# A change to a kernel

A Trainium2 kernel in raw Bass. Each change is traced through the code before it is run; then its result is given, and at the end why.

## The inputs

From the reference program:

~~~python
kernel_name = 'mk_gnn_ffn_d1_gnn_r32_df2a62'
~~~

The reference program's inputs, by name, type and shape:

~~~text
x: float32 [3125, 256]
src: int32 [50000]
dst: int32 [50000]
edge_type_3: int32 [50000]
L0_gnn_Win: float32 [256, 256]
L0_gnn_b_in: float32 [256]
L0_gnn_Wq: float32 [3, 256, 256]
L0_gnn_bq: float32 [3, 256]
L0_gnn_Wk: float32 [3, 256, 256]
L0_gnn_bk: float32 [3, 256]
L0_gnn_Wv: float32 [3, 256, 256]
L0_gnn_bv: float32 [3, 256]
L0_gnn_Eemb: float32 [3, 3, 256]
L0_gnn_Wo: float32 [3, 256, 256]
L0_gnn_bo: float32 [3, 256]
L0_gnn_ln_g: float32 [3, 256]
L0_gnn_ln_b: float32 [3, 256]
L0_gnn_W1: float32 [256, 256]
L0_gnn_b1: float32 [256]
L0_gnn_W2: float32 [256, 256]
L0_gnn_b2: float32 [256]
L0_ffn_Wr: float32 [256, 8]
L0_ffn_br: float32 [8]
L0_ffn_ln_g: float32 [8, 256]
L0_ffn_ln_b: float32 [8, 256]
L0_ffn_W1: float32 [8, 256, 1024]
L0_ffn_b1: float32 [8, 1024]
L0_ffn_W2: float32 [8, 1024, 256]
L0_ffn_b2: float32 [8, 256]
~~~

## The kernel

This version passes the check below. Parts that the changes do not touch are left out, as marked.

~~~python
from collections import namedtuple
from contextlib import ExitStack
import numpy as np
import concourse.bass as bass
from concourse import mybir
ALU = mybir.AluOpType
ACT = mybir.ActivationFunctionType
AX = mybir.AxisListType
F32 = mybir.dt.float32
BF16 = mybir.dt.bfloat16
I32 = mybir.dt.int32
ds = bass.ds
P = 128
N, D, H, DH, E, L = 3125, 256, 4, 64, 50000, 3
NT = -(-N // P)
NP = NT * P
G = 5
NG = NT // G
W = 16
NW = NP // W
EC = -(-E // P)
EF = E // P
ER = E - EF * P
CH = 13
NCH = EF // CH
UB = 4
TURN = 4
# ... lines 28 to 33 stand in the diff
EPS = 1e-5
X = 8
HID = 1024
HC = HID // P
# ... lines 38 to 41 left out
assert NT % G == 0 and EF % (2 * CH) == 0 and ET >= (E + -(-N // W) * (P - 1)) // P
KN = 2 * G + 1
NOB = -(-(ET // TG) // 8)
# ... lines 45 to 48 left out
def build(nc, A, out):
    ctx = ExitStack()
    with ctx:
        def sb(name, shape, dt=F32):
            return ctx.enter_context(nc.sbuf_tensor(name, shape, dt))
# ... lines 54 to 58 left out
        kv_d = dram("kv_d", [NP, 2 * D])
        rec_d = dram("rec_d", [P * ET, 2], I32)
        wid_d = dram("wid_d", [P * 5], I32)
        ident = sb("ident", [P, P])
# ... lines 63 to 65 left out
        iotab = sb("iotab", [P, NW], BF16)
        tileid = sb("tileid", [P, 5])
        maskc = sb("maskc", [P, TG, D], BF16)
# ... lines 69 to 71 left out
        n_kv, n_qa, n_oh = TURN * UB * 2 * D, NW * W * H, ET * W // 2
        o_qa, o_oh = n_kv, n_kv + n_qa
        o_cnt = o_oh + 2 * n_oh
        arena = sb("arena", [P, o_cnt + NT * P])
# ... lines 76 to 91 stand in the diff
        early_b = early.bitcast(BF16)
        n_lo, n_code, n_win = 2 * CH * P, 2 * CH * NT * TYPES, 2 * CH * NW
        oh_lo = early_b[:, 0:n_lo].rearrange("p (b k n) -> p b k n", b=2, k=CH)
        oh_code = early_b[:, n_lo:n_lo + n_code].rearrange("p (b k n) -> p b k n", b=2, k=CH)
# ... lines 96 to 98 left out
        idx_in = early[:, at_f + 3 * EC:at_f + 6 * EC].bitcast(I32).rearrange("p (a c) -> p a c", a=3)
        sorting = arena[:, o_oh:o_oh + 4 * EC].bitcast(I32)
# ... lines 101 to 105 left out
        wt_i = sb("wt_i", [P, 2, NW], I32)
        wt_f = sb("wt_f", [P, NW])
        wt_end = sb("wt_end", [P, NW])
# ... lines 109 to 113 left out
        wid = sb("wid", [1, ET], I32)
# ... lines 115 to 121 left out
        rec = sb("rec", [P, ET, 2], I32)
        onehot = arena[:, o_oh:o_oh + n_oh].bitcast(BF16).rearrange("p (t s) -> p t s", s=W)
        ohT = arena[:, o_oh + n_oh:o_cnt].bitcast(BF16).rearrange("p (t n) -> p t n", n=P)
# ... lines 125 to 183 left out
        eid = sb("eid", [1, 64], I32)
        tokl = sb("tokl", [P, MT], I32)
        tok_s = sb("tok_s", [P, 2], I32)
        wcol = sb("wcol", [P, G, 2])
        yidx = sb("yidx", [P, G, 2], I32)
        x1_d = dram("x1_d", [NP, D])
        xn_d = dram("xn_d", [NP, D])
        tok_d = dram("tok_d", [P * MT, 1], I32)
        eid_d = dram("eid_d", [P], I32)
        y_d = dram("y_d", [P * MT, D])
        bank = [ctx.enter_context(nc.psum_tensor(f"bank{i}", [P, 512], F32)) for i in range(8)]
        bank_b = [b[:, :].bitcast(BF16) for b in bank]
        names = ("const_landed idx_landed start_ready spare fields_ready ohlo_ready ohcode_ready hist_used "
                 "hist_done hist_copied wincnt_done base_ready ohwin_ready rank_ready rank_read "
                 "slot_ready rec_blank rec_filled wid_ready wid_stored wid_landed rec_landed onehot_ready "
                 "ranks_all code_copied oht_done oht_copied cnt_done cnt_copied chain_s chain_r slot_copied "
                 " chain_in mean_ready std_ready x0_ready xT_done xT_ready proj_done hout_ready "
# ... lines 201 to 207 stand in the diff
                 "m_idx m_xT_done m_xe_ready m_h_done m_h_ready m_y_done m_y_ready "
                 "c_idx c_part c_out").split()
        S = namedtuple("Semaphores", names)(*[sem(n) for n in names])
        rows_landed = [sem(f"rows_landed{j}") for j in range(G)]
        rows_stored = [sem(f"rows_stored{j}") for j in range(G)]
        gathered = [sem(f"gathered{k}") for k in range(TURN * UB)]
# ... lines 214 to 218 left out
        consts = [(w_in[:, :, :], A.win), (b_in[:, :], A.b_in), (ident[:, :], A.c_ident), (identb[:, :], A.c_identb),
                  (below[:, :], A.c_below), (notbelow[:, :], A.c_notbelow), (selq, A.c_selq),
                  (iotab[:, :], A.c_iota), (tileid[:, :], A.c_tileid), (maskc[:, :, :], A.c_mask),
# ... lines 222 to 225 left out
        late = [(wf1, A.wf1), (wf2, A.wf2), (bf2, A.bf2), (scan0, A.c_scan0), (w2r, A.w2)]
        layer_weights = [(wq[:, :, :], A.wq), (bq[:, :], A.bq), (wkv[:, :, :], A.wkv), (bkv[:, :], A.bkv),
                         (wo[:, :, :], A.wo), (eeT[:, :, :], A.eeT), (bo4[:, :], A.bo4), (lng[:, :], A.lng), (lnb[:, :], A.lnb)]
        def hold(eng, s, value):
            eng.wait_ge(s, value)
            eng.sem_inc(S.spare, 1)
# ... lines 232 to 236 left out
        def _(sp):
# ... lines 238 to 241 left out
            sp.dma_start(rec_d.rearrange("(p t) x -> p t x", p=P), rec[:, :, :]).then_inc(S.rec_filled, 16)
# ... lines 243 to 257 left out
            sp.dma_start(wid[:, :], wid_d[0:ET].rearrange("(a t) -> a t", a=1)).then_inc(S.wid_landed, 16)
# ... lines 259 to 267 left out
            def q_stores(l, i):
                for j in range(G):
                    n = i * G + j
                    hold(sp, S.kvp_ready, l * NT + n + 3)
                    sp.dma_start(kv_d[rows(n), :], kvout[:, j, :]).then_inc(kvo_stored[j], 16)
            def q_phase(l):
                for j in range(G):
                    hold(sp, h_stored[j], (l + 1) * NG * 16 + 16)
                for dst, src in layer_weights:
                    sp.dma_start(dst, src[ds(l, 1)].squeeze(0) if not isinstance(l, int) else src[l]).then_inc(S.wl_landed, 16)
# ... lines 278 to 295 left out
            sp.dma_start(rec[:, :, :], rec_d.rearrange("(p t) x -> p t x", p=P)).then_inc(S.rec_landed, 16)
# ... lines 297 to 302 left out
            sp.wait_ge(S.sums_copied, (L + 1) * NT)
# ... lines 304 to 333 left out
            def w1_load(m, p, r):
                sp.dma_start(w1s[:, p, :], A.pack[ds(sp.snap(sreg[r]), 1)].squeeze(0)).then_inc(m_w1_landed[p], 16)
# ... lines 336 to 338 left out
            def m_turn(i, last):
                if not last:
                    sp.load(sreg, eid[0:1, ds(i * 2 + 2, 2)])
                for p in range(2):
# ... lines 343 to 346 left out
                    sp.dma_start(y_d[ds(m * P, P), :], hout[:, p, :]).then_inc(y_stored[p], 16)
# ... lines 348 to 361 left out
            with nc.sync.Fori(1, NG) as i:
# ... lines 363 to 365 left out
            for j in range(G):
                sp.wait_ge(rows_stored[j], NG * 48 + 32)
        @block.gpsimd
        def _(pool):
# ... lines 370 to 376 stand in the diff
            for j in range(G):
                pool.sem_inc(rows_stored[j], 32)
            for p in range(2):
                pool.sem_inc(y_stored[p], 16)
            for j in range(G):
                pool.sem_inc(h_stored[j], 16)
                pool.sem_inc(kvo_stored[j], 16)
            pool.sem_inc(S.start_ready, 1)
            pool.wait_ge(S.const_landed, 16 * nconst)
            pool.wait_ge(S.fields_ready, 1)
            def one_hot_code(c, b, k0, n):
                hold(pool, S.hist_used, c + 1)
                pool.tensor_copy(code_s[:, b, 0:n], code_f[:, ds(k0, n)]).then_inc(S.code_copied, 1)
# ... lines 390 to 399 left out
            def scatter(c, b, k0, n, r):
                hold(pool, S.slot_ready, c + 1)
                pool.tensor_copy(slot_s[:, b, 0:n], slot_all[:, ds(k0, n)]).then_inc(S.slot_copied, 1)
                pool.tensor_copy(pay_s[:, b, 0:n, :], pay[:, ds(k0, n), :]).then_inc(S.slot_copied, 1)
                hold(pool, S.slot_copied, 2 * c + 2)
                for k in range(n):
                    pool.indirect_dma_start(
                        rec_d, bass.IndirectOffsetOnAxis(slot_s[0:r, b, k:k + 1], 0), pay_s[0:r, b, k, :], None,
# ... lines 408 to 410 left out
            with nc.gpsimd.Fori(1, NCH // 2) as i:
# ... lines 412 to 416 left out
            pool.wait_ge(S.rec_landed, 16)
            def e_phase(l):
                hold(pool, S.sums_copied, (l + 1) * NT)
                pool.memset(acc, 0.0).then_inc(S.sums_zeroed, 1)
# ... lines 421 to 436 stand in the diff
                    for j in range(G):
                        n = i * G + j
                        hold(pool, S.upd_done, l * NT + n + 1)
                        pool.tensor_copy(cnt_s[:, j, :], cntT[:, ds(n, 1), :].squeeze(1)).then_inc(S.cnts_ready, 1)
            with nc.gpsimd.Fori(0, L - 1) as l:
# ... lines 442 to 448 left out
            for t in range(NT):
                r = min(P, N - t * P)
                for k in range(2):
                    pool.indirect_dma_start(
                        tok_d, bass.IndirectOffsetOnAxis(tok_at[0:r, 2, k, t:t + 1], 0), tokid[0:r, t:t + 1], None,
                    ).then_inc(S.tok_scattered, 16)
            pool.wait_ge(S.tokl_landed, 16)
            def m_gather(m, p):
                pool.tensor_copy(tok_s[:, p:p + 1], tokl[:, ds(m, 1)]).then_inc(S.m_idx, 1)
                hold(pool, S.m_idx, m + 1)
                pool.indirect_dma_start(xin[:, p, :], None, xn_d, bass.IndirectOffsetOnAxis(tok_s[:, p:p + 1], 0),
                                        ).then_inc(gathered[G + p], 16)
# ... lines 461 to 468 left out
            with nc.gpsimd.Fori(0, NG) as i:
                hold(pool, S.c_out, i * G + G)
                pool.tensor_copy(yidx[:, :, :], slot2[:, :, ds(i * G, G)].rearrange("p k t -> p t k")).then_inc(S.c_idx, 1)
                pool.tensor_copy(wcol[:, :, :], cols[:, 6:8, ds(i * G, G)].rearrange("p k t -> p t k")).then_inc(S.c_idx, 1)
                hold(pool, S.c_idx, 2 * i + 2)
                for j in range(G):
                    for k in range(2):
                        pool.indirect_dma_start(
                            (zb if k == 0 else xnb)[:, j, :], None, y_d, bass.IndirectOffsetOnAxis(yidx[:, j, k:k + 1], 0),
                        ).then_inc(gathered[j], 16)
        @block.vector
# ... lines 480 to 486 stand in the diff
                ins.then_inc(S.chain_s, 1)
                dve.wait_ge(S.chain_s, cs[0])
            dve.wait_ge(S.idx_landed, 16)
            src, dst, typ = idx_in[:, 0, :], idx_in[:, 1, :], idx_in[:, 2, :]
            link(dve.tensor_scalar(tmp_i, src, 7, None, ALU.arith_shift_right))
            link(dve.scalar_tensor_tensor(out=code_f, in0=tmp_i, scalar=float(TYPES), in1=typ,
                                          op0=ALU.mult, op1=ALU.add))
# ... lines 494 to 497 left out
            link(dve.tensor_scalar(tmp_i, src, W - 1, None, ALU.bitwise_and))
# ... lines 499 to 519 left out
            dve.sem_inc(S.hist_copied, 1)
# ... lines 521 to 527 left out
            dve.tensor_tensor(wt_base[:, 1, :], wt_base[:, 0, :], bank[3][:, 0:NW], ALU.add).then_inc(S.base_ready, 1)
# ... lines 529 to 531 left out
            dve.tensor_scalar(wid_i[:, :], wid_f[:, :], -1.0, None, ALU.add).then_inc(S.wid_ready, 1)
            def slots(c, b, k0, n):
# ... lines 534 to 551 left out
                dve.scalar_tensor_tensor(out=slot_all[:, ds(k0, n)], in0=rank_i[:, 1, 0:n], scalar=float(ET),
                                         in1=rank_i[:, 2, 0:n], op0=ALU.mult, op1=ALU.add).then_inc(S.slot_ready, 1)
# ... lines 554 to 558 left out
            def normalise(src, landed, chain, m, std_ready, dst, done):
# ... lines 560 to 566 left out
                dve.reciprocal(rs[:, :], sd[:, :]).then_inc(chain, 1)
                hold(dve, chain, m * KN + KN)
                for j in range(G):
                    dve.tensor_scalar(dst[:, j, :], src[:, j, :], mv[:, j, 0:1], rs[:, j:j + 1],
                                      ALU.subtract, ALU.mult).then_inc(done, 1)
            with nc.vector.Fori(0, NG) as i:
                normalise(xin, lambda j: hold(dve, rows_landed[j], (i + 1) * 16), S.chain_in, i, S.std_ready, x0, S.x0_ready)
                for j in range(G):
# ... lines 575 to 577 left out
                    dve.tensor_tensor(hout[:, j, :], bank[j][:, 0:D], b_in[:, :], ALU.add).then_inc(S.hout_ready, 1)
            def q_phase(l):
                hold(dve, S.wl_landed, (l + 1) * 16 * NWL)
                dve.tensor_scalar(bq8[:, :], bq[:, :], 1.0 / 8.0, None, ALU.mult).then_inc(S.bias_ready, 1)
                with nc.vector.Fori(0, NG) as i:
                    for j in range(G):
                        n = l * NT + i * G + j
                        hold(dve, S.kvp_done, n + 1)
# ... lines 586 to 638 stand in the diff
                dve.tensor_tensor(eewo[:, :], bank[7][0:TYPES, 0:D], bo4[:, :], ALU.add).then_inc(S.ee_ready, 1)
                with nc.vector.Fori(0, NG) as i:
                    for j in range(G):
                        n = l * NT + i * G + j
                        hold(dve, rows_landed[j], (NG * (2 + 2 * l) + i + 1) * 16)
                        hold(dve, S.upd_done, n + 1 + G)
                        dve.tensor_tensor(x0[:, j, :], bank[j][:, 0:D], xin[:, j, :], ALU.add).then_inc(S.h_u, 1)
                    hold(dve, S.h_u, (l * NG + i + 1) * G + G)
                    normalise(x0, lambda j: None, S.chain_u, l * NG + i, S.std_u, x0, S.x0_u)
                    for j in range(G):
                        n = l * NT + i * G + j
                        dve.wait_ge(S.x0_u, n + 1)
                        dve.tensor_tensor(x0[:, j, :], x0[:, j, :], lng[:, :], ALU.mult).then_inc(S.mean_u, 1)
                    for j in range(G):
                        n = l * NT + i * G + j
                        dve.wait_ge(S.mean_u, n + 1)
                        dve.tensor_tensor(x0[:, j, :], x0[:, j, :], lnb[:, :], ALU.add).then_inc(S.mean_ready, 1)
# ... lines 656 to 661 left out
            dve.wait_ge(S.rec_landed, 16)
            for c in range(4):
                n = ET // 4
                t = rec[:, c * n:(c + 1) * n, 1]
# ... lines 666 to 672 stand in the diff
                e_phase(l)
                u_phase(l)
                q_phase(l + 1)
            e_phase(L - 1)
            u_phase(L - 1)
            dve.wait_ge(S.w2_landed, 16 * len(late))
            with nc.vector.Fori(0, NG) as i:
                normalise(xo, lambda j: hold(dve, rows_landed[j], ROWS_F + (i + 1) * 32), S.chain_f, 3 * i, S.f_std, x0, S.f_x0)
                hold(dve, S.f_x0, (i + 1) * G)
                dve.tensor_tensor(x0, x0, xo, ALU.add).then_inc(S.f_xs, 1)
                hold(dve, S.f_xs, i + 2)
                dve.tensor_tensor(x0, x0, bf2[:, :].unsqueeze(1).to_broadcast([P, G, D]), ALU.add).then_inc(S.chain_y, 1)
                hold(dve, S.chain_y, i + 1)
                for j in range(G):
                    hold(dve, S.f_adj_done, i * G + j + 1)
                    hold(dve, rows_stored[j], (i + 1) * 32)
                    dve.tensor_tensor(hout[:, j, :], bank[j][:, 0:D], x0[:, j, :], ALU.add).then_inc(S.f_x1, 1)
# ... lines 690 to 692 left out
                dve.tensor_tensor(lg[:, ds(i * G, G), :], bank[5][:, 0:G * X].rearrange("p (j e) -> p j e", e=X),
                                  brw[:, :].unsqueeze(1).to_broadcast([P, G, X]), ALU.add).then_inc(S.f_lg_ready, 1)
# ... lines 695 to 707 left out
            dve.tensor_tensor(t1, lg[:, :, :], wide(tot), ALU.subtract).then_inc(S.r_exp, 1)
# ... lines 709 to 736 left out
            dve.sem_inc(S.r_occ, 1)
# ... lines 738 to 756 left out
            dve.scalar_tensor_tensor(out=tok_at[:, 2], in0=tok_at[:, 0], scalar=float(MT), in1=tok_at[:, 1],
                                     op0=ALU.mult, op1=ALU.add).then_inc(S.r_slots, 1)
            with nc.vector.Fori(0, MT // 2) as i:
                for p in range(2):
# ... lines 761 to 763 left out
                    dve.tensor_tensor(hout[:, p, :], bank[5 + p][:, 0:D], w1s[:, p, PACK - D:PACK], ALU.add).then_inc(S.m_y_ready, 1)
            dve.sem_inc(S.c_out, G)
            with nc.vector.Fori(0, NG) as i:
                for j in range(G):
# ... lines 768 to 770 left out
                    dve.scalar_tensor_tensor(out=x0[:, j, :], in0=zb[:, j, :], scalar=wcol[:, j, 0:1], in1=xo[:, j, :],
                                             op0=ALU.mult, op1=ALU.add).then_inc(S.c_part, 1)
                for j in range(G):
# ... lines 774 to 776 left out
                    dve.scalar_tensor_tensor(out=xin[:, j, :], in0=xnb[:, j, :], scalar=wcol[:, j, 1:2], in1=x0[:, j, :],
                                             op0=ALU.mult, op1=ALU.add).then_inc(S.c_out, 1)
        @block.scalar
        def _(act):
            for c in range(7):
                n = min(4, NT - 4 * c)
                act.wait_ge(S.cnt_done, c + 1)
                act.activation(cntT[:, 4 * c:4 * c + n, :], bank[6 + c % 2][0:TYPES, 0:n * P].rearrange("p (t n) -> p t n", n=P),
                               ACT.Copy).then_inc(S.cnt_copied, 1)
            with nc.scalar.Fori(0, NG) as i:
                hold(act, S.chain_in, i * KN + 2 * G)
                act.activation(sd[:, :], mv[:, :, 1], ACT.Sqrt, bias=epsc[:, :]).then_inc(S.std_ready, 1)
                for j in range(G):
                    n = i * G + j
                    hold(act, S.xT_done, n + 1)
                    act.activation(xT[:, j, :, :], bank[j][:, D:2 * D].rearrange("p (c n) -> p c n", n=P),
                                   ACT.Copy).then_inc(S.xT_ready, 1)
            def q_phase(l):
                hold(act, S.bias_ready, l + 1)
                with nc.scalar.Fori(0, NG) as i:
                    for j in range(G):
                        n = l * NT + i * G + j
                        hold(act, S.hT_done, n + 1 + G)
                        act.activation(xT[:, j, :, :], bank[j][:, 0:D].rearrange("p (c n) -> p c n", n=P),
                                       ACT.Copy).then_inc(S.hT_ready, 1)
                    for j in range(G):
                        n = l * NT + i * G + j
                        hold(act, S.q_done, n + 1)
                        for h in range(H):
                            r = (h % 2) * DH
                            ins = act.activation(
                                qt[:, ds((i * G + j) * (P // W), P // W), :].rearrange("p w (s h) -> p w s h", h=H)[:, :, :, h],
                                bank[j][r:r + DH, D + (h // 2) * P:D + (h // 2 + 1) * P].rearrange("p (w s) -> p w s", s=W),
# ... lines 810 to 839 stand in the diff
                    for j in range(G):
                        for r in range(2):
                            ins = act.activation(
                                aggT[r * DH:(r + 1) * DH, j, :, :].rearrange("p c (w s) -> p c w s", s=W),
                                acc[:, ds((i * G + j) * (P // W), P // W), :].rearrange("p w (s c r) -> p c w s r", c=KC, r=2)[:, :, :, :, r],
                                ACT.Copy)
                        ins.then_inc(S.sums_copied, 1)
                    hold(act, S.chain_u, (l * NG + i) * KN + 2 * G)
                    act.activation(sd[:, :], mv[:, :, 1], ACT.Sqrt, bias=epsc[:, :]).then_inc(S.std_u, 1)
            q_phase(0)
            for c in range(NOB):
                act.wait_ge(S.oht_done, c + 1)
# ... lines 852 to 858 stand in the diff
                e_phase(l)
                u_phase(l)
                q_phase(l + 1)
            e_phase(L - 1)
            u_phase(L - 1)
            with nc.scalar.Fori(0, NG) as i:
                def turned(done, off, to, ready):
                    for j in range(G):
                        hold(act, done, i * G + j + 1 + off)
                        act.activation(to[:, j, :, :], bank[j][:, 0:D].rearrange("p (c n) -> p c n", n=P), ACT.Copy).then_inc(ready, 1)
# ... lines 869 to 879 left out
                for j in range(G):
                    hold(act, S.f_zT_done, i * G + j + 1)
                    act.activation(xT[:, j, :, :], bank[j][:, D:2 * D].rearrange("p (c n) -> p c n", n=P), ACT.Copy).then_inc(S.f_zT_ready, 1)
                std(2)
            act.wait_ge(S.r_exp, 1)
            act.activation(small(0), small(1), ACT.Exp).then_inc(S.r_exped, 1)
# ... lines 886 to 911 left out
        def _(pe):
            pe.wait_ge(S.const_landed, 16 * nconst)
            pe.wait_ge(S.start_ready, 1)
            mm = pe.matmul
# ... lines 916 to 946 left out
            def ranks(c, b, n):
                pe.wait_ge(S.ohwin_ready, c + 1)
                def after(k):
# ... lines 950 to 952 left out
                for k in range(n):
                    mm(bank[4 + k % 2][:, 0:NW], below[:, :], oh_win[:, b, k, :],
                       start=False, stop=False, skip_group_check=True).then_inc(S.rank_ready, 1)
# ... lines 956 to 975 left out
            def q_phase(l):
                hold(pe, S.wl_landed, (l + 1) * 16 * NWL)
                with nc.tensor.Fori(0, NG) as i:
                    for j in range(G):
# ... lines 980 to 982 left out
                        for c in range(KC):
                            ins = pe.transpose(bank[j][:, c * P:(c + 1) * P], xin[:, j, c * P:(c + 1) * P], ident[:, :])
                        ins.then_inc(S.hT_done, 1)
                    for j in range(G):
                        n = l * NT + i * G + j
                        pe.wait_ge(S.hT_ready, n + 1)
                        for a in range(KC):
                            for c in range(KC):
                                ins = mm(bank[j][:, D + a * P:D + (a + 1) * P], wq[:, c, a * P:(a + 1) * P], xT[:, j, c, :],
                                         start=(c == 0), stop=(c == KC - 1), skip_group_check=True)
                        ins.then_inc(S.q_done, 1)
                        pe.wait_ge(S.kvp_ready, n + 1)
                        for c in range(KC):
                            ins = mm(bank[5 + j % 3][:, :], xT[:, j, c, :], wkv[:, c, :], start=(c == 0), stop=(c == KC - 1))
# ... lines 997 to 1040 stand in the diff
                    ins = mm(bank[7][0:TYPES, 0:D], eeT[:, c, :], wo[:, c, :], start=(c == 0), stop=(c == KC - 1))
                ins.then_inc(S.ee_done, 1)
                hold(pe, S.ee_ready, l + 1)
                with nc.tensor.Fori(0, NG) as i:
                    for j in range(G):
                        n = l * NT + i * G + j
                        pe.wait_ge(S.sums_copied, n + 1 + NT)
                        pe.wait_ge(S.cnts_ready, n + 1)
                        pe.wait_ge(S.h_u, n + 1)
                        for c in range(KC):
                            mm(bank[j][:, 0:D], aggT[:, j, c, :], wo[:, c, :], start=(c == 0), stop=False)
                        mm(bank[j][:, 0:D], cnt_s[:, j, :], eewo[:, :], start=False, stop=True).then_inc(S.upd_done, 1)
# ... lines 1053 to 1069 left out
            pe.wait_ge(S.w2_landed, 16 * len(late))
            with nc.tensor.Fori(0, NG) as i:
# ... lines 1072 to 1093 left out
                for j in range(G):
                    pe.wait_ge(S.f_zT_ready, i * G + j + 1)
                    for c in range(KC):
                        ins = mm(bank[5][:, j * X:(j + 1) * X], xT[:, j, c, :], wr[:, c, :], start=(c == 0), stop=(c == KC - 1),
                                 skip_group_check=True)
# ... lines 1099 to 1104 left out
            mm(bank[6][:, 256:256 + X], onesb[:, :], oex[:, 1, :, NT - 1], start=False, stop=True,
               skip_group_check=True).then_inc(S.r_rank, 1)
            def hidden(i, p):
                m = 2 * i + p
                pe.wait_ge(gathered[G + p], (L * NTURN + i + 1) * 16)
# ... lines 1110 to 1138 left out
def constants():
    bf = mybir.dt.np(BF16)
    r = np.arange(P)
    before = (r[:, None] < r[None, :])
# ... lines 1143 to 1208 left out
~~~

## The check

Each version is built for the chip and then run in the instruction-level simulator with its race detector on. The run must end, and the outputs must be finite and agree with the reference within bounds. A version can fail by a data race, a semaphore race, a deadlock, NaN or inf, wrong values, a read of memory that it has not written, or a refusal by the build. The simulator fills memory that was never written with NaN and refuses most reads of bytes that still belong to an earlier tile.

## Change 1, to the kernel above

~~~diff
--- before.py
+++ after.py
@@ -28,6 +28,9 @@
 ET = -(-(E // P + -(-N // W)) // (UB * TURN)) * UB * TURN
 NB = ET // UB
 NTURN = NB // TURN
+TILES = TURN * UB
+PAIRS = TILES // 2
+LAG = 4
 TG = 8
 KC = D // P
 BIG = float(2.0 ** 100)
@@ -76,16 +79,16 @@
         qa = arena[:, o_qa:o_oh].rearrange("p (w x) -> p w x", w=NW)
         qt, acc = qa[0:DH], qa[DH:P]
         kv = arena[:, 0:n_kv].rearrange("p (b u n) -> p b u n", b=TURN, u=UB)
-        gidx = sb("gidx", [P, TURN, UB], I32)
-        kt_s = sb("kt_s", [P, 2, KC, P])
-        qbd = sb("qbd", [P, 2, P])
+        gidx = sb("gidx", [P, 2, TILES // 2], I32)
+        kt_s = sb("kt_s", [P, 2, 2, KC, P])
+        qbd = sb("qbd", [P, 4, 2, P])
         sc = sb("sc", [P, 2, UB, H, H])
         mx = sb("mx", [P, 2, UB, H])
         sx = sb("sx", [P, 2, UB, H, H])
         ex = sb("ex", [P, 2, UB, H, H])
         sm = sb("sm", [P, 2, UB, H])
         rc = sb("rc", [P, 2, UB, H])
-        at = sb("at", [P, 2, UB, H, H])
+        at_s = sb("at_s", [P, 2, UB, H, H])
         att = sb("att", [P, 2, UB, W, H, H])
         selq = arena[:, o_cnt:o_cnt + P // W * P].rearrange("p (q n) -> p q n", q=P // W)
         early = arena[:, 0:n_kv]
@@ -201,7 +204,7 @@
                  "wl_landed bias_ready  hT_done hT_ready q_done q_ready kvp_done kvp_ready "
                  "ee_done ee_ready sums_zeroed sums_copied  "
                  "idx_ready kT_done kT_ready score_done score_read exp_in exp_out att_ready chain_e chain_a "
-                 "agg_done edges_all  cnts_ready upd_done chain_u mean_u std_u x0_u h_u  "
+                 "agg_done sums_read edges_all  cnts_ready upd_done chain_u mean_u std_u x0_u h_u  "
                  "f_hT_done f_xT_ready f_u_done f_r_ready f_adj_done chain_f f_std f_x0 f_xs chain_y f_x1 f_z f_xn f_zT_done "
                  "f_zT_ready f_lg_done f_lg_ready r_exp r_exped chain_x r_occ r_rank r_slots w2_landed tok_blank "
                  "tok_filled tok_scattered eid_stored eid_landed tokl_landed "
@@ -370,7 +373,8 @@
             pool.memset(rec[:, :, 0:1], 0).then_inc(S.rec_blank, 1)
             pool.memset(rec[:, :, 1:2], W).then_inc(S.rec_blank, 1)
             for s, k in ((S.hist_used, 2), (S.x0_ready, G), (S.hT_done, G), (S.q_ready, G), (S.kvp_ready, 2),
-                         (S.sums_copied, NT), (S.agg_done, TURN), (S.upd_done, G), (S.h_u, G), (S.score_read, 4)):
+                         (S.sums_copied, NT), (S.agg_done, PAIRS), (S.upd_done, G), (S.h_u, G), (S.score_read, 4),
+                         (S.att_ready, LAG), (S.sums_read, LAG + 2)):
                 pool.sem_inc(s, k)
             for s, k in ((S.f_hT_done, G), (S.f_xs, 1), (S.c_part, G), (S.m_y_done, 2)):
                 pool.sem_inc(s, k)
@@ -421,16 +425,37 @@
                 hold(pool, S.sums_zeroed, l + 1)
                 for j in range(G):
                     hold(pool, kvo_stored[j], (l + 1) * NG * 16 + 16)
-                with nc.gpsimd.Fori(0, NTURN) as i:
-                    for b in range(TURN):
-                        n = l * NB + i * TURN + b
-                        hold(pool, S.agg_done, n + 1)
-                        pool.tensor_copy(gidx[:, b, :], rec[:, ds((i * TURN + b) * UB, UB), 0]).then_inc(S.idx_ready, 1)
-                        hold(pool, S.idx_ready, n + 1)
-                        for u in range(UB):
+                HT, HP = TILES // 2, PAIRS // 2
+                def indices(i, h):
+                    pool.tensor_copy(gidx[:, h, :], rec[:, ds(i * TILES + h * HT, HT), 0]).then_inc(S.idx_ready, 1)
+                def half(n, h, after):
+                    hold(pool, S.idx_ready, pool.snap(n * 2 + h + 1))
+                    for p in range(h * HP, (h + 1) * HP):
+                        hold(pool, S.agg_done, after[p])
+                        for t in (2 * p, 2 * p + 1):
                             pool.indirect_dma_start(
-                                kv[:, b, u, :], None, kv_d, bass.IndirectOffsetOnAxis(gidx[:, b, u:u + 1], 0),
-                            ).then_inc(gathered[b * UB + u], 16)
+                                kv[:, t // UB, t % UB, :], None, kv_d, bass.IndirectOffsetOnAxis(gidx[:, h, t - h * HT:t - h * HT + 1], 0),
+                            ).then_inc(gathered[t], 16)
+                def landed(h, value):
+                    for t in range(h * HT, (h + 1) * HT):
+                        hold(pool, gathered[t], value)
+                indices(0, 0)
+                with nc.gpsimd.Fori(0, NTURN - 1) as i:
+                    n = l * NTURN + i
+                    after = [pool.snap(n * PAIRS + p + 1) for p in range(PAIRS)]
+                    before = pool.snap(n * 16)
+                    landed(1, before)
+                    indices(i, 1)
+                    half(n, 0, after)
+                    landed(0, pool.snap(n * 16 + 16))
+                    indices(i + 1, 0)
+                    half(n, 1, after)
+                n = l * NTURN + NTURN - 1
+                after = [pool.snap(n * PAIRS + p + 1) for p in range(PAIRS)]
+                landed(1, pool.snap(n * 16))
+                indices(NTURN - 1, 1)
+                half(n, 0, after)
+                half(n, 1, after)
             def u_phase(l):
                 hold(pool, S.edges_all, l + 1)
                 with nc.gpsimd.Fori(0, NG) as i:
@@ -480,7 +505,7 @@
         def _(dve):
             dve.memset(epsc[:, :], EPS).then_inc(S.chain_s, 1)
             dve.memset(wt_one[:, :], 1.0).then_inc(S.chain_s, 1)
-            dve.memset(qbd[:, :, :], 0.0).then_inc(S.chain_s, 1)
+            dve.memset(qbd[:, :, :, :], 0.0).then_inc(S.chain_s, 1)
             cs = [3]
             def link(ins):
                 cs[0] += 1
@@ -586,53 +611,74 @@
                         hold(dve, kvo_stored[j], (l * NG + i + 1) * 16)
                         dve.tensor_tensor(kvout[:, j, :], bank[5 + j % 3][:, :], bkv[:, :], ALU.add).then_inc(S.kvp_ready, 1)
             KE = 4
-            def softmax(l, i, b, first):
-                n = l * NB + i * TURN + b
-                p, q = b % 2, (b % 2) * 2
-                c = n * KE
-                dve.wait_ge(S.score_done, n + 1)
-                for h2 in range(2):
-                    dve.tensor_reduce(
-                        sc[:, p, 2 * h2:2 * h2 + 2], bank[q + h2][:, :].rearrange("p (t g s h) -> p t h g s", t=2, g=H, s=W),
-                        AX.X, ALU.max).then_inc(S.score_read, 1)
-                dve.wait_ge(S.score_read, 2 * n + 6)
-                dve.tensor_reduce(mx[:, p], sc[:, p], AX.X, ALU.max).then_inc(S.chain_e, 1)
-                dve.wait_ge(S.chain_e, c + 1)
-                dve.tensor_tensor(sx[:, p], sc[:, p], mx[:, p].unsqueeze(3).to_broadcast([P, UB, H, H]),
-                                  ALU.subtract).then_inc(S.exp_in, 1)
-                if not first:
-                    sums(l, i * TURN + b - 2, p)
-                dve.wait_ge(S.exp_out, n + 1)
-                dve.reduce_sum(sm[:, p], ex[:, p], AX.X).then_inc(S.chain_e, 1)
-                dve.wait_ge(S.chain_e, c + 2)
-                dve.reciprocal(rc[:, p], sm[:, p]).then_inc(S.chain_e, 1)
-                dve.wait_ge(S.chain_e, c + 3)
-                dve.tensor_tensor(at[:, p], ex[:, p], rc[:, p].unsqueeze(3).to_broadcast([P, UB, H, H]),
-                                  ALU.mult).then_inc(S.chain_e, 1)
-                dve.wait_ge(S.chain_e, c + 4)
-                dve.tensor_tensor(
-                    att[:, p].rearrange("p t s h g -> p t s (h g)"),
-                    at[:, p].rearrange("p t h g -> p t (h g)").unsqueeze(2).to_broadcast([P, UB, W, H * H]),
-                    onehot[:, ds((i * TURN + b) * UB, UB), :].unsqueeze(3).to_broadcast([P, UB, W, H * H]),
-                    ALU.mult).then_inc(S.att_ready, 1)
-            def sums(l, m, p):
-                n = l * NB + m
-                dve.load(wreg, wid[0:1, ds(m * UB, UB)])
-                dve.wait_ge(S.agg_done, n + 1 + TURN)
-                for u in range(UB):
-                    w = dve.snap(wreg[u])
-                    a = acc[:, ds(w, 1), :].squeeze(1)
-                    dve.tensor_tensor(a, bank[6 + p][0:DH, u * 64:(u + 1) * 64], a, ALU.add).then_inc(S.chain_a, 1)
-                    hold(dve, S.chain_a, n * UB + u + 1)
             def e_phase(l):
                 hold(dve, S.sums_zeroed, l + 1)
-                for b in range(TURN):
-                    softmax(l, 0, b, b < 2)
+                def best(p, at):
+                    dve.wait_ge(S.score_done, at[p])
+                    dve.tensor_reduce(
+                        sc[:, p // 2 % 2, 2 * (p % 2):2 * (p % 2) + 2], bank[p % 4][:, :].rearrange("p (t g s h) -> p t h g s", t=2, g=H, s=W),
+                        AX.X, ALU.max).then_inc(S.score_read, 1)
+                def exponents(j, n, at):
+                    q = j % 2
+                    dve.wait_ge(S.score_read, at[2 * j + 1 + 4])
+                    dve.tensor_reduce(mx[:, q], sc[:, q], AX.X, ALU.max).then_inc(S.chain_e, 1)
+                    dve.wait_ge(S.chain_e, dve.snap((n * TURN + j) * KE + 1))
+                    dve.tensor_tensor(sx[:, q], sc[:, q], mx[:, q].unsqueeze(3).to_broadcast([P, UB, H, H]),
+                                      ALU.subtract).then_inc(S.exp_in, 1)
+                def weights(i, j, n):
+                    q, c = j % 2, (n * TURN + j) * KE
+                    dve.wait_ge(S.exp_out, dve.snap(n * TURN + j + 1))
+                    dve.reduce_sum(sm[:, q], ex[:, q], AX.X).then_inc(S.chain_e, 1)
+                    dve.wait_ge(S.chain_e, dve.snap(c + 2))
+                    dve.reciprocal(rc[:, q], sm[:, q]).then_inc(S.chain_e, 1)
+                    dve.wait_ge(S.chain_e, dve.snap(c + 3))
+                    dve.tensor_tensor(at_s[:, q], ex[:, q], rc[:, q].unsqueeze(3).to_broadcast([P, UB, H, H]),
+                                      ALU.mult).then_inc(S.chain_e, 1)
+                    dve.wait_ge(S.chain_e, dve.snap(c + 4))
+                    dve.tensor_tensor(
+                        att[:, q].rearrange("p t s h g -> p t s (h g)"),
+                        at_s[:, q].rearrange("p t h g -> p t (h g)").unsqueeze(2).to_broadcast([P, UB, W, H * H]),
+                        onehot[:, ds((i * TURN + j) * UB, UB), :].unsqueeze(3).to_broadcast([P, UB, W, H * H]),
+                        ALU.mult).then_inc(S.att_ready, 2)
+                def windows(i):
+                    dve.load(wreg, wid[0:1, ds(i * TILES, TILES)])
+                def sums(n, p, done):
+                    dve.wait_ge(S.agg_done, done)
+                    for u in range(2):
+                        w = dve.snap(wreg[2 * p + u], min_val=0, max_val=NW - 1)
+                        a = acc[:, ds(w, 1), :].squeeze(1)
+                        for r in range(2):
+                            k = (n * PAIRS + p) * 4 + 2 * u + r
+                            c = u * P + r * DH
+                            if u or r:
+                                dve.wait_ge(S.chain_a, dve.snap(k))
+                            ins = dve.tensor_tensor(a, bank[6 + p % 2][r * DH:(r + 1) * DH, c:c + DH], a, ALU.add)
+                            ins.then_inc(S.chain_a, 1)
+                    dve.wait_ge(S.chain_a, dve.snap((n * PAIRS + p) * 4 + 4))
+                    dve.sem_inc(S.sums_read, 1)
+                def turn(i, first):
+                    n = l * NTURN + i
+                    at = [dve.snap(n * PAIRS + p + 1) for p in range(PAIRS + LAG)]
+                    def late(p):
+                        if p >= LAG:
+                            if p == LAG:
+                                windows(i)
+                            sums(n, p - LAG, at[p + PAIRS - LAG])
+                        elif not first:
+                            sums(n - 1, p + PAIRS - LAG, at[p + PAIRS - LAG])
+                    for j in range(TURN):
+                        best(2 * j, at)
+                        late(2 * j)
+                        best(2 * j + 1, at)
+                        exponents(j, n, at)
+                        late(2 * j + 1)
+                        weights(i, j, n)
+                turn(0, True)
                 with nc.vector.Fori(1, NTURN) as i:
-                    for b in range(TURN):
-                        softmax(l, i, b, False)
-                sums(l, NB - 2, 0)
-                sums(l, NB - 1, 1)
+                    turn(i, False)
+                n = l * NTURN + NTURN - 1
+                for p in range(PAIRS - LAG, PAIRS):
+                    sums(n, p, dve.snap(n * PAIRS + p + 1 + PAIRS))
                 dve.sem_inc(S.edges_all, 1)
             def u_phase(l):
                 hold(dve, S.ee_done, l + 1)
@@ -666,7 +712,7 @@
                 dve.tensor_tensor(onehot[:, c * n:(c + 1) * n, :],
                                   iotab[:, 0:W].unsqueeze(1).to_broadcast([P, n, W]),
                                   t.unsqueeze(2).to_broadcast([P, n, W]), ALU.is_equal).then_inc(S.onehot_ready, 1)
-            wreg = [dve.alloc_register(f"wv{u}") for u in range(UB)]
+            wreg = [dve.alloc_register(f"wv{u}") for u in range(TILES)]
             dve.wait_ge(S.wid_landed, 16)
             dve.wait_ge(S.onehot_ready, 4)
             with nc.vector.Fori(0, L - 1) as l:
@@ -810,30 +856,38 @@
                                 ACT.Identity, bias=bq8[r:r + DH, h // 2:h // 2 + 1], scale=0.125)
                         ins.then_inc(S.q_ready, 1)
             def e_phase(l):
-                def tiles(i, b, us):
-                    for u in us:
-                        t = l * ET + (i * TURN + b) * UB + u
-                        hold(act, S.kT_done, t + 1)
-                        act.activation(kt_s[:, u % 2, :, :], bank[4 + u % 2][:, 0:D].rearrange("p (c n) -> p c n", n=P), ACT.Copy)
-                        w = act.snap(areg[u])
+                def queries(p):
+                    for u in range(2):
+                        w = act.snap(areg[2 * p + u], min_val=0, max_val=NW - 1)
                         q = qt[:, ds(w, 1), :].squeeze(1)
-                        act.activation(qbd[0:DH, u % 2, 0:64], q, ACT.Copy)
-                        act.activation(qbd[DH:P, u % 2, 64:128], q, ACT.Copy).then_inc(S.kT_ready, 1)
-                def exps(n, p):
-                    hold(act, S.exp_in, n + 1)
-                    act.activation(ex[:, p], sx[:, p], ACT.Exp).then_inc(S.exp_out, 1)
-                def batch(i, b, first):
-                    act.load(areg, wid[0:1, ds((i * TURN + b) * UB, UB)])
-                    tiles(i, b, (0, 1))
-                    if not first:
-                        exps(l * NB + i * TURN + b - 1, (b + 1) % 2)
-                    tiles(i, b, (2, 3))
-                for b in range(TURN):
-                    batch(0, b, b == 0)
-                with nc.scalar.Fori(1, NTURN) as i:
-                    for b in range(TURN):
-                        batch(i, b, False)
-                exps(l * NB + NB - 1, 1)
+                        act.activation(qbd[0:DH, p % 4, u, 0:64], q, ACT.Copy)
+                        act.activation(qbd[DH:P, p % 4, u, 64:128], q, ACT.Copy)
+                def keys(p, at):
+                    act.wait_ge(S.kT_done, at[p])
+                    act.activation(kt_s[:, p % 2], bank[4 + p % 2][:, :].rearrange("p (u c n) -> p u c n", u=2, n=P),
+                                   ACT.Copy).then_inc(S.kT_ready, 1)
+                def exps(n, j):
+                    act.wait_ge(S.exp_in, act.snap(n * TURN + j + 1))
+                    act.activation(ex[:, j % 2], sx[:, j % 2], ACT.Exp).then_inc(S.exp_out, 1)
+                def turn(i, first, last):
+                    n = l * NTURN + i
+                    at = [act.snap(n * PAIRS + p + 1) for p in range(PAIRS)]
+                    for p in range(PAIRS):
+                        keys(p, at)
+                        if p + 1 < PAIRS:
+                            queries(p + 1)
+                        elif not last:
+                            act.load(areg, wid[0:1, ds((i + 1) * TILES, TILES)])
+                            queries(0)
+                        if p % 2 == 0 and (p or not first):
+                            exps(n if p else n - 1, (p // 2 - 1) % TURN)
+                act.load(areg, wid[0:1, 0:TILES])
+                queries(0)
+                turn(0, True, False)
+                with nc.scalar.Fori(1, NTURN - 1) as i:
+                    turn(i, False, False)
+                turn(NTURN - 1, False, True)
+                exps(l * NTURN + NTURN - 1, TURN - 1)
             def u_phase(l):
                 hold(act, S.edges_all, l + 1)
                 with nc.scalar.Fori(0, NG) as i:
@@ -852,7 +906,7 @@
                 n = min(8, ET // TG - 8 * c)
                 act.activation(ohT[:, 8 * c:8 * c + n, :], bank_b[c % 2][:, 0:n * P].rearrange("p (t n) -> p t n", n=P),
                                ACT.Copy).then_inc(S.oht_copied, 1)
-            areg = [act.alloc_register(f"wa{u}") for u in range(UB)]
+            areg = [act.alloc_register(f"wa{u}") for u in range(TILES)]
             act.wait_ge(S.wid_landed, 16)
             act.wait_ge(S.chain_s, 3)
             with nc.scalar.Fori(0, L - 1) as l:
@@ -997,44 +1051,57 @@
                         ins.then_inc(S.kvp_done, 1)
                 hold(pe, S.q_ready, (l + 1) * NT + G)
             def e_phase(l):
-                def scores(i, b):
-                    n = l * NB + i * TURN + b
-                    def turn_keys(u):
-                        t = n * UB + u
-                        pe.wait_ge(gathered[b * UB + u], (l * NTURN + i + 1) * 16)
+                def keys(p, landed):
+                    for t in (2 * p, 2 * p + 1):
+                        pe.wait_ge(gathered[t], landed)
                         for c in range(KC):
-                            ins = pe.transpose(bank[4 + u % 2][:, c * P:(c + 1) * P], kv[:, b, u, c * P:(c + 1) * P], ident[:, :])
-                        ins.then_inc(S.kT_done, 1)
-                    turn_keys(0)
-                    for u in range(UB):
-                        if u + 1 < UB:
-                            turn_keys(u + 1)
-                        bk = bank[2 * (b % 2) + u // 2][:, (u % 2) * D:(u % 2 + 1) * D]
-                        pe.wait_ge(S.score_read, 2 * n + 1 + u // 2)
-                        mm(bk, ohT[:, ds(i * 2 + b // 2, 1), :].squeeze(1), maskc[:, (b % 2) * UB + u, :],
-                           start=True, stop=False, skip_group_check=True)
-                        pe.wait_ge(S.kT_ready, n * UB + u + 1)
+                            o = (t % 2) * D + c * P
+                            ins = pe.transpose(bank[4 + p % 2][:, o:o + P], kv[:, t // UB, t % UB, c * P:(c + 1) * P], ident[:, :])
+                    ins.then_inc(S.kT_done, 1)
+                def scores(i, p, at):
+                    bk = bank[p % 4]
+                    pe.wait_ge(S.score_read, at[p])
+                    mm(bk[:, :], ohT[:, ds(i * 2 + p // 4, 1), :].squeeze(1),
+                       maskc[:, 2 * (p % 4):2 * (p % 4) + 2, :].rearrange("p t n -> p (t n)"),
+                       start=True, stop=False, skip_group_check=True)
+                    pe.wait_ge(S.kT_ready, at[p])
+                    for u in range(2):
                         for c in range(KC):
-                            ins = mm(bk[:, c * P:(c + 1) * P], kt_s[:, u % 2, c, :], qbd[:, u % 2, :],
+                            o = u * D + c * P
+                            ins = mm(bk[:, o:o + P], kt_s[:, p % 2, u, c, :], qbd[:, p % 4, u, :],
                                      start=False, stop=(c == KC - 1), skip_group_check=True)
                     ins.then_inc(S.score_done, 1)
-                def aggregate(n, b):
-                    pe.wait_ge(S.att_ready, n + 1)
-                    for u in range(UB):
-                        for g in range(H):
-                            ins = mm(bank[6 + b % 2][0:DH, u * 64:(u + 1) * 64], kv[:, b, u, D + g * DH:D + (g + 1) * DH],
-                                     att[:, b % 2, u, :, :, g].rearrange("p s h -> p (s h)"),
-                                     start=(g == 0), stop=(g == H - 1), skip_group_check=True)
+                def aggregate(p, weights, read):
+                    if p % 2 == 0:
+                        pe.wait_ge(S.att_ready, weights)
+                    pe.wait_ge(S.sums_read, read)
+                    for t in (2 * p, 2 * p + 1):
+                        b, u = t // UB, t % UB
+                        for g in range(0, H, 2):
+                            ins = mm(bank[6 + p % 2][:, t % 2 * P:(t % 2 + 1) * P], kv[:, b, u, D + g * DH:D + (g + 2) * DH],
+                                     att[:, b % 2, u, :, :, g:g + 2].rearrange("p s h g -> p g (s h)"),
+                                     start=(g == 0), stop=(g == H - 2), skip_group_check=True)
                     ins.then_inc(S.agg_done, 1)
-                for b in range(TURN):
-                    scores(0, b)
-                    if b:
-                        aggregate(l * NB + b - 1, b - 1)
-                with nc.tensor.Fori(1, NTURN) as i:
-                    for b in range(TURN):
-                        scores(i, b)
-                        aggregate(l * NB + i * TURN + b - 1, (b - 1) % TURN)
-                aggregate(l * NB + NB - 1, TURN - 1)
+                def turn(i, first, last):
+                    n = l * NTURN + i
+                    at = [pe.snap(n * PAIRS + p + 1) for p in range(PAIRS)]
+                    here, ahead = pe.snap(n * 16 + 16), pe.snap(n * 16 + 32)
+                    for p in range(PAIRS):
+                        if p + 1 < PAIRS:
+                            keys(p + 1, here)
+                        elif not last:
+                            keys(0, ahead)
+                        if p >= LAG or not first:
+                            aggregate((p - LAG) % PAIRS, at[p + 1 - p % 2], at[p])
+                        scores(i, p, at)
+                keys(0, pe.snap(l * NTURN * 16 + 16))
+                turn(0, True, False)
+                with nc.tensor.Fori(1, NTURN - 1) as i:
+                    turn(i, False, False)
+                turn(NTURN - 1, False, True)
+                n = l * NTURN + NTURN
+                for p in range(LAG):
+                    aggregate(PAIRS - LAG + p, pe.snap(n * PAIRS + p + 2), pe.snap(n * PAIRS + p + 1))
             def u_phase(l):
                 hold(pe, S.edges_all, l + 1)
                 for c in range(KC):
~~~

### Trace

1. Hunks. ET = 592, NB = 148, NTURN = 37, and Q = 8n+p names the global pair.
- Constants `TILES` 16, `PAIRS` 8, `LAG` 4.
- `gidx` becomes [P,2,8], `kt_s` doubles, `qbd` has 4 slots of 2, `at` becomes `at_s`.
- New semaphore `sums_read`.
- Seeds: `agg_done` 8, `att_ready` 4, `sums_read` 6, `score_read` still 4.
- Pool gathers run in halves, with `landed` waits on `gathered`.
- The `qbd` memset takes the new shape.
- DVE works per pair in `best` and `sums`, on banks 0-3 and 6-7, and per batch in `exponents` and `weights`.
- `wreg` grows to 16.
- ACT: `queries`, `keys`, `exps`, on banks 4-5.
- `areg` grows to 16.
- PE: `keys`, `scores`, `aggregate` per pair.

2. Do the counts meet?
- `score_read`: PE waits Q+1 before writing bank Q%4. After `best(Q-4)` the value is 4+(Q-3) = Q+1. `exponents` waits `at[2*j+5]` = 8n+2j+6, the value after `best(2j+1)`.
- `att_ready`: at even step Q, PE aggregates pair Q-4 and waits `at[p+1]` = Q+2. Batch (Q-4)/2 brings 4+2((Q-4)/2+1) = Q+2. At Q=4 that is 6, the first `weights`. The odd step reuses the same batch. The tail p=0 waits 298 = 4+2·147 (batch 146), p=2 waits 300 (batch 147).
- `sums_read`: aggregating A = Q-4 waits A+5, and `sums(A-2)` brings 6+(A-1). That is the last reader of bank 6+A%2. The increment is a `sem_inc`, but it follows `wait_ge(S.chain_a, ...*4+4)`, so the four adds have completed.
- `agg_done`: DVE waits `at[p+4]` = 8n+p+5 for pair 8n+p-4, which brings 8+A+1, the same number. The largest index is 11 in a list of 12. Pool waits Q+1, meaning pair Q-8, the previous user of those `kv` tiles.
- Each of these advances by 296 a layer, which equals 37·8, so layers 1 and 2 line up.

3. Pool. `idx_ready` goes 1 for (0,0), 2 for (0,1), 3 for (1,0): half h of turn n gives 2n+h+1, which `half` waits for, 74 a layer. Can a copy overwrite indices a gather still reads? `indices(i,1)` follows `landed(1, n*16)` and `indices(i+1,0)` follows `landed(0, n*16+16)`. The opening `indices(0,0)` of a later layer follows `hold(pool, S.edges_all, l+1)`, which lies behind every gather through PE and DVE. Each `gathered[t]` still gains 37·16 a layer, so `(L*NTURN+i+1)*16` in `hidden` holds. Only one gather per semaphore is in flight, because the next waits on `agg_done`.

4. Is there a cycle? PE step Q runs `keys(Q+1)`, `aggregate(Q-4)`, `scores(Q)`. At Q=4 the aggregate needs `weights` of batch 0, which needs `exps` at ACT step 2, which needs `keys(2)` from PE step 1 and `scores(1)`. All are earlier. At Q=6, `sums(0)` is needed; DVE runs it after `best(4)`, and `scores(4)` is issued. At step 7, `keys(0, ahead)` needs tiles 0 and 1 of the next turn, released by pair 0, aggregated at step 4; Pool first finishes `half(n,1)`, released by steps 0 to 3. At step 3, `keys(4)` needs the previous pair 4, aggregated at step 0. In the tail, `aggregate(294)` needs `sums(292)`, first in the DVE tail, and batch 147, whose `exps` closes the ACT phase. Every wait points backwards.

5. Buffer reuse. The Trainium skill, in "PSUM — Partial Sum Buffer", states that matmuls start and complete in program order and that the ScalarE queue is strict FIFO.
- Bank 4+(Q+1)%2: its last reader is ACT `keys(Q-1)`, and `scores(Q-1)` waited `kT_ready` Q.
- `kt_s[Q%2]`: ACT waits `kT_done` Q+1, raised by a transpose issued after `scores(Q-2)`.
- `qbd[(Q+1)%4]`: written behind the same wait; its last reader is `scores(Q-3)`. PE reads it after `kT_ready` from the later activation `keys(Q+1)` on the same queue. The off-diagonal zeros come from the memset, behind `act.wait_ge(S.chain_s, 3)`.
- `att[q]` in batch B: last read by pairs 2B-4 and 2B-3; `late(2j+1)` waits on 2B-3 just before `weights`. In the first turn, batches 0 and 1 follow the previous layer's tail waits. That wait also covers `at_s`.
- `sc`, `sx`, `ex`: the `exp_out` wait of batch B-2 and the `chain_e` waits precede the rewrite.

6. A removed wait. The old ACT code held on `kT_done` before reading `qt`, and that lay behind `hold(pe, S.q_ready, (l+1)*NT+G)`. The opening `queries(0)` now reads `qt` straight after `q_phase` on ACT with no wait. It reads windows `wid[0]` and `wid[1]`. If those belong to early groups, ACT's `hold(act, S.hT_done, n+1+G)` in later groups orders them, provided PE waits on `q_ready` before reusing `bank[j]`. The seed `(S.q_ready, G)` fits that use, but lines 980 to 982 are left out, as is the computation of `wid`. From `queries(1)` on, the `kT_done` wait orders the read. The printed lines show no race here and do not fully close it.

7. Values. The mask matmul uses `i*2+p//4` and tiles `2*(p%4)+u`, equal to the old `b//2` and `(b%2)*UB+u`. It writes 512 columns, one bank, with `start=True`, so every later matmul accumulates. In `aggregate` the output is [128,128]: rows are (g offset, d), columns (g offset, s h). Groups g=0 and g=2 accumulate, so diagonal block r holds heads r and r+2. `sums` reads rows `r*DH` and columns `u*P+r*DH`, both diagonal blocks, giving all four heads. The second tile's `start` clears bits only after the first tile's group has finished. `(s h)` merges, since strides are 16 and 4 with H=4.

8. Registers and adds. `windows(i)` loads at p=4; steps 0 to 3 use `wreg[8..15]` from the previous load, steps 4 to 7 use `wreg[0..7]` from the new one, and the tail uses the last load. ACT reloads `areg` after `queries(7)`. The adds to `acc` chain on k = 4Q+2u+r, and the closing wait covers the next pair's first add and `edges_all`. Each add has one PSUM input and one SBUF input. The nested `late` does not hide the outer list used by `len(late)`.

9. Build. SBUF grows by 2048 bytes for `kt_s` and 3072 for `qbd`; the total cannot be formed. On the register budget for 16 loaded registers plus 12 snaps, and on `snap` of a plain integer in `e_phase(L-1)`, the Trainium skill does not say.

10. Every count agrees, no cycle appears and the arithmetic matches. The riskiest new access is the opening `queries(0)`, resting on `hold(act, S.hT_done, n + 1 + G)`; next comes a refusal for registers or space. Neither follows from the printed lines, so the version is expected to pass.

Verdict before the run: it passes the check (chance of passing: 64 in 100).

### Result

The version passed the check. It also gave the right result on a Trainium2 chip.

## Why change 1 passed

A near version failed with a data race:

~~~text
PsumBankConflict: PSUM bank conflict (core 0): DVE READ(bank6) and the earlier PE WRITE(bank6) both use PSUM bank 6, partitions 0-31, and nothing orders them: the earlier instruction is PE instruction #1655 and engine DVE is only synchronized with PE instructions through #1647.
Prior Instruction I-8926 :  PE Matmult out=[dt.float32@bank6_set+384:[[512, 128], [1, 128]]] in=[dt.float32@att_set+770:[[2048, 128], [1, 2], [4, 64]], dt.float32@arena_set+1920:[[33664, 128], [1, 128]]] start_tensor_calc=False stop_tensor_calc=True tile_size=(128, 128) tile_position=(0, 0)  update:S[agg_done]++1
[cut]
~~~

From that version to this one (the hunks that bear on the fault; 2 others are left out):

~~~diff
--- before.py
+++ after.py
@@ -375,5 +375,5 @@
             for s, k in ((S.hist_used, 2), (S.x0_ready, G), (S.hT_done, G), (S.q_ready, G), (S.kvp_ready, 2),
                          (S.sums_copied, NT), (S.agg_done, PAIRS), (S.upd_done, G), (S.h_u, G), (S.score_read, 4),
-                         (S.att_ready, LAG), (S.sums_read, 2 * LAG)):
+                         (S.att_ready, LAG), (S.sums_read, LAG + 2)):
                 pool.sem_inc(s, k)
             for s, k in ((S.f_hT_done, G), (S.f_xs, 1), (S.c_part, G), (S.m_y_done, 2)):
@@ -650,8 +650,8 @@
                         for r in range(2):
                             k = (n * PAIRS + p) * 4 + 2 * u + r
-                            c = ((p % 2) * 2 + u) * P + r * DH
+                            c = u * P + r * DH
                             if u or r:
                                 dve.wait_ge(S.chain_a, dve.snap(k))
-                            ins = dve.tensor_tensor(a, bank[6 + p // 2 % 2][r * DH:(r + 1) * DH, c:c + DH], a, ALU.add)
+                            ins = dve.tensor_tensor(a, bank[6 + p % 2][r * DH:(r + 1) * DH, c:c + DH], a, ALU.add)
                             ins.then_inc(S.chain_a, 1)
                     dve.wait_ge(S.chain_a, dve.snap((n * PAIRS + p) * 4 + 4))
@@ -1079,5 +1079,5 @@
                         b, u = t // UB, t % UB
                         for g in range(0, H, 2):
-                            ins = mm(bank[6 + p // 2 % 2][:, u * P:(u + 1) * P], kv[:, b, u, D + g * DH:D + (g + 2) * DH],
+                            ins = mm(bank[6 + p % 2][:, t % 2 * P:(t % 2 + 1) * P], kv[:, b, u, D + g * DH:D + (g + 2) * DH],
                                      att[:, b % 2, u, :, :, g:g + 2].rearrange("p s h g -> p g (s h)"),
                                      start=(g == 0), stop=(g == H - 2), skip_group_check=True)
~~~

The weakest place was banks 6 and 7, written by `aggregate` on PE and read by `sums` on DVE. The Trainium skill, "PSUM — Partial Sum Buffer", states that two engines on one bank and quadrant collide even at disjoint columns, and the message agrees.

The near version put two pairs into `bank[6 + p // 2 % 2]`. The matmul named is the last one of pair 1 (tile 3, g = 2): `bank6_set+384` is 3·128, `att_set+770` is 3·256+2, `arena_set+1920` is 3·512+256+128. The DVE read is likely `sums` of pair 0. It follows `best(4)`, which orders DVE through `scores(4)`. The four transposes of `keys(6)` and the four matmuls of pair 1 match the gap from #1647 to #1655. In the first turn that matmul's `sums_read` wait is 6, already met by the seed `2 * LAG` = 8.

In this version `bank[6 + p % 2]` sends pair 1 to bank 7. The next writer of bank 6 is pair 2, whose `pe.wait_ge(S.sums_read, read)` needs 7. With the seed `LAG + 2` = 6, only `sums` of pair 0 supplies that, after its closing `chain_a` wait. Alternating banks with the seed left at 8 would leave pair 2 unordered against that read (not run).

The trace in hindsight. Step 6 is inexact for layer 0: there the ACT waits on `oht_done`, `wid_landed` and `chain_s` stand between `q_phase(0)` and the opening `queries(0)`, so "no wait" holds only for the later layers. Step 2 decided it: aggregating A waits A+5, and `sums(A-2)` brings 6+(A-1), the last reader of that bank. Step 10 ranked the opening `queries(0)` as riskiest, whereas the near run failed on bank 6, which step 2 closed without naming the same-bank rule. Step 6 rested on left-out lines; the race detector found nothing there, and one right chip result does not prove that order. The build settles the doubts of step 9 on registers, `snap` and space.

To carry over. When a change regroups matmul outputs that DVE reads while PE runs ahead, list per PSUM bank, not per column range, which writer can overlap each read. Then recount the seed of the release semaphore against the distance at which that bank is reused.
